# A change to a kernel

A Trainium2 kernel in Tile. Each change is traced through the code before it is run; then its result is given, and at the end why.

## The inputs

The reference program's inputs, by name, type and shape:

~~~text
x: float32 [2708, 128]
adj: float32 [2708, 2708]
L0_gnn_W: float32 [128, 128]
L0_gnn_b: float32 [128]
L1_gnn_W: float32 [128, 128]
L1_gnn_a: float32 [1, 256]
L2_gnn_weight: float32 [128, 128]
L2_gnn_bias: float32 [128]
L3_gnn_node_weight: float32 [256, 128]
L3_gnn_node_bias: float32 [128]
L3_gnn_edge_weight: float32 [128, 128]
L3_gnn_edge_bias: float32 [128]
~~~

## The kernel

This version passes the check below. Parts that the changes do not touch are left out, as marked.

~~~python
import itertools
import math
from contextlib import ExitStack, contextmanager, nullcontext
import concourse.bass as bass
import concourse.tile as tile
from concourse import mybir
from concourse.masks import make_identity
from concourse._compat import with_exitstack
F32 = mybir.dt.float32
F16 = mybir.dt.float16
BF16 = mybir.dt.bfloat16
F32R = mybir.dt.float32r
I32 = mybir.dt.int32
AF = mybir.ActivationFunctionType
ALU = mybir.AluOpType
AX = mybir.AxisListType
N = 2708
F = 128
P = 128
NT = (N + P - 1) // P
NP = NT * P
BW = 512
NB = (N + BW - 1) // BW
KH = NT // 2
HALF = N // 2
SAMPLES = (1, 2, 3)
NS = len(SAMPLES) * P
CAP = 126
FIRST = NS // P
GM = 26
SENTINEL = 1.0e29
EMPTY = -1.0e5
RC_MAX = 10.0
MAXNORM = 1.0 - 0.004
MIN_NORM = 1e-15
MIN_NORM2 = 1e-30
LN_EPS = 1e-5
ATANH_MAX = 0.5 * math.log((1.0 + MAXNORM) / (1.0 - MAXNORM))
def rows(t):
    return min(P, N - t * P)
def width(b):
    return min(BW, N - b * BW)
def tiles(b):
    return range(b * (BW // P), min(NT, (b + 1) * (BW // P)))
# ... lines 45 to 62 left out
):
    nc = tc.nc
    const = ctx.enter_context(tc.tile_pool(name="const", bufs=1))
    col = ctx.enter_context(tc.tile_pool(name="col", bufs=1))
    psum = ctx.enter_context(tc.tile_pool(name="psum", bufs=1, space=bass.MemoryType.PSUM))
    ident = const.tile([P, P], F32, tag="ident", name="ident")
    make_identity(nc, ident)
    ones = const.tile([P, P], F32, tag="ones", name="ones")
    nc.gpsimd.memset(ones, 1.0)
    mean_w = const.tile([P, P], F32, tag="mean_w", name="mean_w")
    nc.gpsimd.memset(mean_w, 1.0 / F)
    centre_w = const.tile([P, P], F32, tag="centre_w", name="centre_w")
    nc.gpsimd.tensor_sub(centre_w, ident, mean_w)
    eps_c = const.tile([P, 1], F32, tag="eps", name="eps_c")
    nc.gpsimd.memset(eps_c, LN_EPS)
    one_c = const.tile([P, 1], F32, tag="one", name="one_c")
    nc.gpsimd.memset(one_c, 1.0)
    ones_b = const.tile([P, P], BF16, tag="ones_b", name="ones_b")
    nc.gpsimd.memset(ones_b, 1.0)
    upper = const.tile([P, P], BF16, tag="upper", name="upper")
# ... lines 83 to 86 left out
    iota_i = const.tile([P, P], I32, tag="iota_i", name="iota_i")
    def iota(name, n, base, step, channel, dt=F32):
        nc.gpsimd.iota(iota_i[:, :n], pattern=[[step, n]], base=base, channel_multiplier=channel)
        t = const.tile([P, n], dt, tag=name, name=name)
        nc.gpsimd.tensor_copy(t, iota_i[:, :n])
        return t
# ... lines 93 to 97 left out
    valid = const.tile([P, NT], F32, tag="valid", name="valid")
    nc.gpsimd.tensor_scalar(valid, node_z, 0.0, None, op0=ALU.is_lt)
    pad_big = const.tile([P, NT], F32, tag="pad_big", name="pad_big")
    nc.gpsimd.tensor_scalar(pad_big, node_z, 0.0, None, op0=ALU.is_ge)
    nc.gpsimd.tensor_scalar(pad_big, pad_big, 1.0e30, None, op0=ALU.mult)
    sel = const.tile([P, 4], BF16, tag="sel", name="sel")
    nc.gpsimd.memset(sel, 0.0)
    behind = const.tile([P, 2], F32, tag="behind", name="behind")
# ... lines 106 to 110 left out
    neg_sum = const.tile([P, NB * NB], F32, tag="neg_sum", name="neg_sum")
    nc.gpsimd.memset(neg_sum, 0.0)
    row_sum = const.tile([P, NT], F32, tag="row_sum", name="row_sum")
    x = const.tile([P, NP], F32, tag="x", name="x")
    nc.gpsimd.memset(x[:, N:], 0.0)
    def load_const(src, shape, name):
        t = const.tile(shape, F32, tag=name, name=name)
        nc.scalar.dma_start(out=t, in_=src)
        return t
# ... lines 120 to 122 left out
    w1ext = const.tile([P, F + 2], F32, tag="w1ext", name="w1ext")
# ... lines 124 to 126 left out
    w2T_s, b2_s, b3n_s, b3e_s = (const.tile([P, F], F32, tag=n, name=n) for n in ("w2T_s", "b2_s", "b3n_s", "b3e_s"))
    w3_s = const.tile([P, 3 * F], F32, tag="w3_s", name="w3_s")
    def load_later():
        nc.scalar.dma_start(out=w2T_s, in_=w2T)
        nc.scalar.dma_start(out=b2_s, in_=b2.partition_broadcast(P))
        nc.scalar.dma_start(out=w3_s[:, :F], in_=w3e)
        nc.scalar.dma_start(out=w3_s[:, F : 2 * F], in_=w3n[:F, :])
        nc.scalar.dma_start(out=w3_s[:, 2 * F :], in_=w3n[F:, :])
        nc.scalar.dma_start(out=b3n_s, in_=b3n.partition_broadcast(P))
        nc.scalar.dma_start(out=b3e_s, in_=b3e.partition_broadcast(P))
    def centre(w, n, name):
        m = const.tile([P, n], F32, tag=name, name=name)
        nc.vector.tensor_reduce(m, w, AX.X, ALU.add)
        nc.vector.tensor_scalar(m, m, 1.0 / F, None, op0=ALU.mult)
        nc.vector.tensor_tensor(w, w, m.unsqueeze(2).to_broadcast([P, n, F]), op=ALU.subtract)
    centre(w0T_s.unsqueeze(1), 1, "w0_m")
    def acc_tile(b, name):
        return psum.tile([P, BW], F32, tag=f"acc{b}", name=name)
    def ps_tile(name):
        return psum.tile([P, BW], F32, tag="ps", name=name, bufs=2)
    pools = {}
    PE, ACT, DVE = mybir.EngineType.PE, mybir.EngineType.Activation, mybir.EngineType.DVE
    latest = {}
    @contextmanager
    def queued(*engines):
        traced = nc.cur_bb.bb.instructions
        n = len(traced)
        with ExitStack() as st:
            for e in engines:
                if e in latest:
                    st.enter_context(tc.issue_after(latest[e]))
            yield
        for i in traced[n:]:
            if i.engine in engines:
                latest[i.engine] = i
    def big_tile(tag, name, node_major=True, bufs=1):
        shape = [P, NT, F] if node_major else [P, NP]
        return pools["big"].tile(shape, F32, tag=tag, name=name, bufs=bufs)
    def bslice(b):
        return slice(b * BW, b * BW + width(b))
    def stream_pool():
        return tc.tile_pool(name="stream", bufs=3)
    def a_row(pool, k):
        t = pool.tile([P, N], F32, tag="as", name=f"as{k}")
        nc.sync.dma_start(out=t[: rows(k), :], in_=adjT[k * P : k * P + rows(k), :])
        return t
    def column_sums(dst, sq, b, w_col):
        for t in tiles(b):
            o = t * P - b * BW
            nc.tensor.matmul(dst[:, t : t + 1], lhsT=sq[:, o : o + P], rhs=w_col, start=True, stop=True)
    def square_block(src, b, name):
        sq = pools["blk"].tile([P, BW], F32, tag="sq", name=name)
        w = width(b)
        if w % P:
            nc.gpsimd.memset(sq[:, w : len(tiles(b)) * P], 0.0)
        nc.scalar.activation(sq[:, :w], src, AF.Square)
        return sq
    def bcast_block(src, b, name):
        ps = ps_tile(name)
        for t in tiles(b):
            o = t * P - b * BW
            nc.tensor.transpose(ps[:, o : o + P], src[:, t : t + 1].to_broadcast([P, P]), ident)
        return ps
    def spread(ps, src, b):
        for i, t in enumerate(tiles(b)):
            nc.tensor.transpose(ps[:, i * P : (i + 1) * P], src[:, i : i + 1].to_broadcast([P, P]), ident)
        return ps
    def group_sums(st, at, sq, b, w_cols):
        for i in range(len(tiles(b))):
            nc.tensor.matmul(
                st[32 * i : 32 * i + 32, at : at + P],
                lhsT=w_cols[:, :32],
                rhs=sq[:, i * P : (i + 1) * P],
                start=True,
                stop=True,
            )
    def three_terms(two, r, rest, term, begun=False):
        n = r.shape[0]
        for i, dst in enumerate((rest, two)):
            src = rest if i else r
            if i or not begun:
                nc.vector.tensor_copy(term, src)
            nc.vector.scalar_tensor_tensor(dst, term, behind[:n, i : i + 1], src, op0=ALU.mult, op1=ALU.add)
    def group_spread(ps, two, b):
        n = 32 * len(tiles(b))
        for i in range(len(tiles(b))):
            nc.tensor.matmul(
                ps[:, i * P : (i + 1) * P],
                lhsT=sel[:n, i : i + 1].to_broadcast([n, P]),
                rhs=two,
                start=True,
                stop=True,
            )
        return ps
    def norm_wide(pv, s, b, out, sq, r):
        w = width(b)
        nc.scalar.activation(sq[:, :w], s, AF.Square)
        nc.tensor.matmul(pv[:, :w], lhsT=mean_w, rhs=sq[:, :w], start=True, stop=True)
        nc.scalar.activation(r[:, :w], pv[:, :w], AF.Sqrt, bias=eps_c)
        nc.vector.reciprocal(r[:, :w], r[:, :w])
        nc.vector.tensor_mul(out, s, r[:, :w])
# ... lines 228 to 241 left out
    def layernorm(s, emit=None):
# ... lines 243 to 250 left out
        rstd = col.tile([P, NT], F32, tag="rstd", name="rstd")
# ... lines 252 to 260 left out
    def c_tile(name, n=NT):
        return col.tile([P, n], F32, tag=name, name=name)
    def clipped_norm(name, src, n=NT):
        t = c_tile(name, n)
        nc.vector.tensor_scalar(t, src, MIN_NORM2, None, op0=ALU.max)
        nc.scalar.activation(t, t, AF.Sqrt)
        return t
    def proj_scale(name, norm, n=NT):
        t = c_tile(name, n)
        nc.vector.tensor_scalar(t, norm, MAXNORM, None, op0=ALU.max)
        nc.vector.reciprocal(t, t)
        nc.vector.tensor_scalar(t, t, MAXNORM, None, op0=ALU.mult)
        return t
# ... lines 274 to 293 left out
    def divided(name, a, b, n=NT):
        t = c_tile(name, n)
        nc.vector.reciprocal(t, b)
        nc.vector.tensor_mul(t, a, t)
        return t
    def multiplied(name, a, b, n=NT):
        t = c_tile(name, n)
        nc.vector.tensor_mul(t, a, b)
        return t
    y = const.tile([P, F], F32, tag="y", name="y")
    y2 = c_tile("y2", 1)
    bsum = const.tile([P, F], F32, tag="bsum", name="bsum")
    w2ext = const.tile([P, F + 1], F32, tag="w2ext", name="w2ext")
    curved = []
    def prepare_rest():
        ysq = const.tile([P, F], F32, tag="ysq", name="ysq")
# ... lines 310 to 324 left out
    def dense_attention(u_sb, xw_d, rc, w_row, w_col):
        with tc.tile_pool(name="l1", bufs=2) as lp, tc.tile_pool(name="slices", bufs=NT) as slp:
# ... lines 327 to 331 left out
            def leaky_exp(t):
                nc.vector.scalar_tensor_tensor(t, t, 0.01, t, op0=ALU.mult, op1=ALU.max)
                nc.scalar.activation(t, t, AF.Exp)
            def prepare(i):
                b, j = steps[i]
                w, jw = width(b), rows(j)
                if j == 0:
# ... lines 339 to 342 left out
                    rb[b] = lp.tile([P, BW], F32, tag="rb", name=f"rb{b}")
# ... lines 344 to 348 left out
                d = lp.tile([P, NT, P], F32, tag="den", name=f"den{i}")
# ... lines 350 to 353 left out
                dt = lp.tile([P, BW], F32, tag="den_t", name=f"den_t{i}")
# ... lines 355 to 357 left out
            def numerator(i):
# ... lines 359 to 362 left out
                for k in range(NT):
                    kw = rows(k)
                    if j == 0:
                        slices[k] = slp.tile([P, BW], F32, tag="sl", name=f"sl{b}_{k}")
# ... lines 367 to 370 left out
                att = lp.tile([P, BW], F32, tag="att", name=f"att{i}")
                inv = lp.tile([P, BW], F32, tag="inv", name=f"inv{i}")
# ... lines 373 to 380 left out
            def aggregate(i, att):
# ... lines 382 to 388 left out
                if j == NT - 1:
                    ut = lp.tile([P, BW], F32, tag="ut", name=f"ut{b}", bufs=1)
# ... lines 391 to 406 left out
    def general_rest(u_sb):
        with stream_pool() as sp, tc.tile_pool(name="l3", bufs=1) as l3:
# ... lines 409 to 432 left out
            def evict_mx(t0, m, ps):
                nc.vector.tensor_copy(mx[:, t0 : t0 + m, :], ps)
                nc.scalar.activation(tmp[:, t0 : t0 + m, :], ps, AF.Square)
# ... lines 436 to 520 left out
            nd = [l3.tile([P, NT, 3, F], BF16, tag=f"nd{n}", name=f"nd{n}") for n in range(n_mask)]
            def evict_p(t0, m, ps):
                nc.vector.tensor_copy(edge[:, t0 : t0 + m, :], ps[:, :, :F])
                for n in range(n_mask):
                    rest = pools["blk"].tile([P, F], F32, tag="rest", name=f"rest{t0}_{n}", bufs=3)
                    for u in range(m):
                        part = ps[:, u, (n + 1) * F : (n + 2) * F]
                        dst = nd[n][:, t0 + u]
                        nc.scalar.copy(dst[:, 0, :], part)
                        nc.vector.tensor_sub(rest, part, dst[:, 0, :])
                        nc.scalar.copy(dst[:, 1, :], rest)
                        nc.vector.tensor_sub(dst[:, 2, :], rest, dst[:, 1, :])
            node_major_products(w3_s, 3 * F, evict_p)
            acc = [acc_tile(b, f"a3_{b}") for b in range(NB)]
            for k in range(NT):
# ... lines 536 to 538 left out
                for n in range(n_mask):
                    m = l3.tile([P, N], BF16, tag=f"mask{n}", name=f"mask{n}_{k}", bufs=1)
                    op = ALU.is_lt if n else ALU.is_gt
                    nc.vector.tensor_scalar(m[:kw, :], at[:kw, :], 0.0, None, op0=op)
                    masks.append(m)
                dg = pools["blk"].tile([P, P], F32, tag="dg", name=f"dg{k}")
# ... lines 545 to 575 left out
    e1_l, e2_l, gj_l, occ_l = (col.tile([P, GM], F32, tag=n, name=n) for n in ("e1_l", "e2_l", "gj_l", "occ_l"))
    inval = col.tile([P, GM], F32, tag="inval", name="inval")
    row_i = col.tile([P, 2, GM], I32, tag="row_i", name="row_i")
    xw_i = col.tile([P, GM], I32, tag="xw_i", name="xw_i")
    flag_i = col.tile([1, 1], I32, tag="flag_i", name="flag_i")
    v = col.tile([P, GM + 1], F32, tag="v", name="v")
    sc = col.tile([P, GM], F32, tag="sc", name="sc")
    bi = col.tile([P, GM], F32, tag="bi", name="bi")
    def group_matrix(dst, g):
        pg = ps_tile(f"gb{g}")
        nc.tensor.transpose(pg[:, :P], gj_l[:, g : g + 1].to_broadcast([P, P]), ident)
        nc.scalar.activation(dst[:, g, 2:], pg[:, 2:P], AF.Relu, scale=sc[:, g : g + 1], bias=bi[:, g : g + 1])
    rc = col.tile([P, NT, 2], F32, tag="rc", name="rc")
    rcl = col.tile([P, 2, NT], F32, tag="rcl", name="rcl")
    cmp_v = col.tile([P, 2, NT], F32, tag="cmp_v", name="cmp_v")
    samples = col.tile([P, NS], F32, tag="samples", name="samples")
    w_first = samples.rearrange("p (g j) -> p g j", j=P)
    counts = col.tile([P, 2, NS], BF16, tag="counts", name="counts")
    nc.gpsimd.memset(counts, 0.0)
    counted = col.tile([P, 2, NT + 1], F32, tag="counted", name="counted")
    nc.gpsimd.memset(counted[:, :, 0:1], 0.0)
    xw = const.tile([P, NT, F], F32, tag="xw", name="xw")
# ... lines 598 to 602 left out
    def prepare_finish():
        pw = ps_tile("pw")
        nc.tensor.matmul(pw[:, :2], lhsT=w1T_s, rhs=a1_s, start=True, stop=True)
        nc.vector.tensor_copy(w1ext[:, F : F + 2], pw[:, :2])
        centre(w1ext[:, :F].unsqueeze(1), 1, "w1_m")
        pb0 = ps_tile("pb0")
        nc.tensor.matmul(pb0[:, :1], lhsT=centre_w, rhs=b0_s, start=True, stop=True)
        nc.vector.tensor_copy(b0_s, pb0[:, :1])
    late = ctx.enter_context(tc.tile_pool(name="late", bufs=1))
    q_b = late.tile([P, NP], F32, tag="q_b", name="q_b")
    ut = late.tile([P, NP], F32, tag="ut", name="ut")
    ctx_keep = ctx.enter_context(ExitStack())
    keep = ctx_keep.enter_context(tc.tile_pool(name="keep", bufs=1))
    keep.tile([P, 2, BW], F32, tag="last", name="last_0", bufs=NB - 1)
# ... lines 617 to 620 left out
        (3, 3): 1, (4, 3): 5,
        (4, 4): 2,
    }
    free_places = [6, 9, 3, 7, 10, 1, 11]
    kept = {}
    fetches = iter([(d, c) for d in range(NB - 2) for c in range(NB)])
    waiting, held = [], {}
    def fetch_next():
        while True:
            if not waiting:
                waiting.extend(itertools.islice(fetches, 1))
            if not waiting:
                return
            d, c = waiting[0]
            if c == NB - 1:
                t = thin_place((0, 1, 2, 0)[d], f"B{d}_{c}")
            elif free_places:
                held.setdefault(d, []).append(free_places.pop(0))
                t = big_place(held[d][-1], f"B{d}_{c}")
            else:
                return
            waiting.pop()
            kept[d, c] = fill_tile(t, d, c)
    e1 = c_tile("e1")
    e2 = c_tile("e2")
    q4 = (N - 4 * BW) // 4
    order = [0, NB - 2, NB - 1, *range(1, NB - 2)]
    steps = iter([(d, i) for d in order for i in range(len(tiles(d)))])
    sums_of = [(c, 0, BW, 32 * c, 0, 0) for c in range(4)]
    sums_of += [(4, i * q4, min(BW, (i + 1) * q4), 32 * i, 1, 0) for i in range(4)]
    sums_of += [(5, 0, width(5), 96, 1, BW - 3 * q4)]
    tot = []
    def whole_sum(n):
        if not tot:
            tot.extend(acc_tile(i, f"t1_{i}") for i in range(2))
        for d, i in itertools.islice(steps, n):
            k = tiles(d)[i]
            kw = rows(k)
            for c, a, b, o, bank, at in sums_of:
                last = nc.tensor.matmul(
                    tot[bank][o : o + 1, at : at + b - a],
                    lhsT=e1[:kw, k : k + 1],
                    rhs=kept[d, c][:kw, i, a:b],
                    start=(k == 0 and at == 0),
                    stop=(d == order[-1] and i == 3),
                    skip_group_check=True,
                )
            if i == len(tiles(d)) - 1:
                if d == NB - 2:
                    free_places.extend([4, 8, 0, 5, 2])
                elif d < NB - 2:
                    free_places.extend(held.pop(d))
                fetch_next()
        return last
    def fill_tile(t, d, c):
        w = width(c)
        k0 = d * BW
        full = width(d) // P
        nc.sync.dma_start(
            out=t[:, :full, :w],
            in_=adjT[k0 : k0 + full * P, bslice(c)].rearrange("(t p) c -> p t c", p=P),
        )
        if full < len(tiles(d)):
            nc.gpsimd.memset(t[:, full, :w], 0.0)
            nc.sync.dma_start(out=t[: N - k0 - full * P, full, :w], in_=adjT[k0 + full * P :, bslice(c)])
        return t
    def big_place(i, name):
        if i == 11:
            return ut[:, : 4 * BW].rearrange("p (t c) -> p t c", c=BW)
        return keep.tile([P, 4, BW], F32, tag=f"place{i}", name=name)
    def thin_place(i, name, nt=4):
        return keep.tile([P, nt, width(NB - 1)], F32, tag=f"thin{i}", name=name)
    with tc.tile_pool(name="tri", bufs=1) as tp:
        z = q_b.rearrange("p (t f) -> p t f", f=F)
        node_major_products(w0T_s, F, lambda t0, m, ps: nc.scalar.copy(z[:, t0 : t0 + m, :], ps))
        dcol = c_tile("dcol")
        nc.gpsimd.memset(row_sum, 0.0)
        acc = [acc_tile(b, f"a0_{b}") for b in range(NB)]
        begun = set()
        def load_tile(d, c):
            name = f"A{d}_{c}"
            if c == NB - 1 and d not in (2, 3):
                t = thin_place(min(d, d % 2 + 2), name, len(tiles(d)))
            elif d < c:
                t = tp.tile([P, 4, BW], F32, tag="up", name=name, bufs=3)
            elif d < NB - 1:
                t = big_place(places[d, c], name)
            else:
                t = keep.tile([P, 2, BW], F32, tag="last", name=name, bufs=NB - 1)
            return fill_tile(t, d, c)
# ... lines 711 to 750 left out
        def unit(c):
            for i, t in enumerate(tiles(c)):
                kw = rows(t)
                if c < NB - 2:
                    own = kept[c, c][:kw, i, i * P : i * P + kw]
                    nc.gpsimd.tensor_add(own, own, ident[:kw, :kw])
                else:
                    nc.tensor.matmul(
                        acc[c][:, i * P : i * P + kw],
# ... lines 760 to 765 left out
        def row_products(c):
            for e in range(c + 1):
                multiply(c, e, kept[c, e])
        def centred(blocks):
            for b in blocks:
                w, cs = width(b), bslice(b)
                xc = ps_tile(f"xc{b}")
                nc.tensor.matmul(xc[:, :w], lhsT=centre_w, rhs=x[:, cs], start=True, stop=True)
                nc.scalar.copy(x[:, cs], xc[:, :w])
        works = {}
        def node_span(c):
            return slice(tiles(c)[0], tiles(c)[-1] + 1)
        def last_products(c, part):
            with queued(PE):
                if part == 0 and c >= NB - 2:
                    unit(c)
                todo = [(d, k) for d in range(NB - 2, NB) if d >= c for k in tiles(d)]
                for d, k in todo[2 * part : 2 * part + 2]:
                    multiply(d, c, kept[d, c], [k])
        def degree_rows(c):
            w = width(c)
            works[c] = tp.tile([P, 4, BW], F32, tag="up", name=f"work{c}", bufs=3)
            with queued(PE):
                pd = spread(ps_tile(f"db{c}"), dcol[:, node_span(c)], c)
            with queued(ACT):
                nc.scalar.copy(works[c][:, 0, :w], pd[:, :w])
        def summed_up(c):
            w, cs = width(c), bslice(c)
            dw, s, sq = (works[c][:, i, :w] for i in range(3))
            with queued(DVE):
                nc.vector.tensor_mul(s, acc[c][:, :w], dw)
                nc.vector.scalar_tensor_tensor(s, s, b0_s, x[:, cs], op0=ALU.add, op1=ALU.add)
            with queued(ACT):
                nc.scalar.activation(sq, s, AF.Square)
        def norm_roots(c):
            w, n = width(c), 32 * len(tiles(c))
            sq, own = works[c][:, 2], works[c][:n, 3]
            pv = acc_tile(c, f"var0_{c}")
            if w % P:
                nc.gpsimd.memset(sq[:, w : len(tiles(c)) * P], 0.0)
            with queued(PE):
                group_sums(pv, 0, sq, c, mean_w)
            r, rest = own[:, :P], own[:, P : 2 * P]
            term, two = (own[:, i * P : (i + 1) * P].bitcast(BF16)[:, :P] for i in (2, 3))
            with queued(ACT):
                nc.scalar.activation(r, pv[:n, :P], AF.Ln, bias=eps_c[:n, :])
                nc.scalar.activation(term, r, AF.Exp, scale=-0.5)
                nc.scalar.activation(r, r, AF.Exp, scale=-0.5)
            with queued(DVE):
                three_terms(two, r, rest, term, True)
            works[c, "r"] = two
        def normed(c):
            w, cs = width(c), bslice(c)
            pr = acc_tile(c, f"rs0_{c}")
            with queued(PE):
                group_spread(pr, works[c, "r"], c)
            with queued(DVE):
                nc.vector.tensor_mul(x[:, cs], works[c][:, 1, :w], pr[:, :w])
        def projected(c):
            ts, span = tiles(c), node_span(c)
            for h, t0 in enumerate(range(ts[0], ts[-1] + 1, 2)):
                px = ps_tile(f"xw{t0}") if h else acc_tile(c, f"xw{t0}")
                with queued(PE):
                    for i in range(2):
                        nc.tensor.matmul(
                            px[:, i * (F + 2) : (i + 1) * (F + 2)],
                            lhsT=x[:, (t0 + i) * P : (t0 + i + 1) * P],
                            rhs=w1ext,
                            start=True,
                            stop=True,
                        )
                pv = px[:, : 2 * (F + 2)].rearrange("p (t f) -> p t f", f=F + 2)
                with queued(ACT):
                    nc.scalar.copy(rc[:, t0 : t0 + 2, :], pv[:, :, F:])
                    nc.scalar.copy(xw[:, t0 : t0 + 2, :], pv[:, :, :F])
            nc.sync.dma_start(
                out=xw_d[ts[0] * P : (ts[-1] + 1) * P, :].rearrange("(t p) f -> p t f", p=P), in_=xw[:, span, :]
            )
        def clamped(c):
            span = node_span(c)
            with queued(DVE):
                nc.vector.tensor_scalar(
                    rcl[:, :, span].rearrange("p i t -> p t i"),
                    rc[:, span, ::-1],
                    RC_MAX,
                    -RC_MAX,
                    op0=ALU.min,
                    op1=ALU.max,
                )
                nc.vector.tensor_copy(cmp_v[:, 0, span], rcl[:, 0, span])
                nc.vector.tensor_scalar(cmp_v[:, 1, span], rcl[:, 1, span], -1.0, None, op0=ALU.mult)
                if c == NB - 1:
                    for i in range(2):
                        nc.vector.tensor_add(cmp_v[:, i, span], cmp_v[:, i, span], pad_big[:, span])
            with queued(ACT):
                nc.scalar.activation(e1[:, span], rcl[:, 0, span], AF.Exp)
            if c == 0:
                ps = ps_tile("samples_ps")
                with queued(PE):
                    for q, t in enumerate(SAMPLES):
                        nc.tensor.transpose(
                            ps[:, q * P : (q + 1) * P], rcl[:, 0, t : t + 1].to_broadcast([P, P]), ident
                        )
                with queued(DVE):
                    nc.vector.tensor_copy(samples, ps[:, :NS])
                    nc.vector.memset(samples[:, 0:1], -SENTINEL)
                    nc.vector.memset(samples[:, 1:2], SENTINEL)
        def count(c, a=0, b=8):
            with queued(DVE):
                for t, i in itertools.islice(itertools.product(tiles(c), range(2)), a, b):
                    nc.vector.scalar_tensor_tensor(
                        counts[:, i, :],
                        samples,
                        cmp_v[:, i, t : t + 1],
                        counts[:, i, :],
                        op0=ALU.is_gt,
                        op1=ALU.add,
                        accum_out=counted[:, i, t + 1 : t + 2],
                    )
        def sum_rows(n):
            with queued(PE):
                return whole_sum(n)
        scaled = None
        below = xw.rearrange("p t f -> p (t f)")[:, : 4 * BW].rearrange("p (t c) -> p t c", c=BW)
        checks = {}
        def check(d, c, t):
            nt, w = len(tiles(d)), width(c)
            with tc.issue_after(rooted[0]) if rooted else nullcontext():
                checks[d, c] = nc.scalar.activation(
                    below[:, :nt, :w],
                    t[:, :nt, :w],
                    AF.Relu,
                    scale=-1.0,
                    accum_out=neg_sum[:, NB * c + d : NB * c + d + 1],
                ).ins
        rooted = []
        for c in range(NB):
            w = width(c)
            part = ut[:, : 4 * BW].rearrange("p (t c) -> p t c", c=BW)
            at = {}
            for d in range(NB):
                at[d] = load_tile(d, c)
                nt = len(tiles(d))
                if d < NB - 2:
                    check(d, c, at[d])
                    if (d, c) == (1, 0):
                        with tc.issue_after(checks[d, c]):
                            load_later()
                if d == 1:
                    with tc.issue_after(scaled) if scaled is not None else nullcontext():
                        nc.vector.tensor_add(part[:, :, :w], at[0][:, :, :w], at[1][:, :, :w])
                elif d > 1:
# ... lines 918 to 930 left out
                row_products(c - 1)
            if c == 2:
                prepare_finish()
        with tc.issue_after(scaled), tc.issue_after(rooted[0]):
            prepare_rest()
        with tc.issue_after(curved[0]):
            latest[ACT] = nc.scalar.preload_act_table_set("natural_log_exp_and_others").ins
        nc.sync.dma_start(out=diag_d, in_=bass.AP(tensor=adjT.tensor, offset=0, ap=[[N + 1, N], [1, 1]]))
        fetch_next()
        degree_rows(0)
        degree_rows(1)
        for c in range(NB - 1):
            for part in range(3):
                last_products(c, part)
                if c and part == 0:
                    norm_roots(c - 1)
                    if c > 1:
                        count(c - 2, 4, 7)
                elif c and part == 1:
                    normed(c - 1)
                    if c > 1:
                        count(c - 2, 7)
            if c:
                projected(c - 1)
                degree_rows(c + 1)
            summed_up(c)
            if c:
                clamped(c - 1)
                count(c - 1, 0, 4 if c < NB - 2 else 1)
        last_products(NB - 1, 0)
        summed_up(NB - 1)
        count(NB - 3, 1, 3)
        norm_roots(NB - 2)
        norm_roots(NB - 1)
        sum_rows(1)
        count(NB - 3, 3, 6)
        normed(NB - 2)
        sum_rows(1)
        normed(NB - 1)
        count(NB - 3, 6)
        projected(NB - 2)
        projected(NB - 1)
        sum_rows(2)
        clamped(NB - 2)
        count(NB - 2)
        clamped(NB - 1)
        count(NB - 1)
    carry0 = xw.rearrange("p t f -> p (t f)")[0:2, :]
    nc.gpsimd.memset(carry0, 0.0)
    with ctx_keep:
        with queued(ACT):
            nc.scalar.activation(e2, rcl[:, 0, :], AF.Exp, scale=0.01)
        with tc.tile_pool(name="sort", bufs=1) as st_p:
            def srt(shape, name, dt=F32, bufs=1, tag=None):
                return st_p.tile(shape, dt, tag=tag or name, name=name, bufs=bufs)
            lim = srt([P, 2, len(SAMPLES)], "lim")
            prev = srt([P, 2, len(SAMPLES)], "prev")
            below_s = [acc_tile(4 + i, f"below{i}") for i in range(2)]
            with queued(PE):
                nc.tensor.matmul(below_s[0][:, :NS], lhsT=ones_b, rhs=counts[:, 0, :], start=True, stop=True)
            for i in range(2):
                if i:
                    nc.tensor.matmul(below_s[i][:, :NS], lhsT=ones_b, rhs=counts[:, i, :], start=True, stop=True)
                for q in range(len(SAMPLES)):
                    nc.tensor.matmul(
                        below_s[i][:, NS + q : NS + q + 1],
                        lhsT=counts[:, i, q * P : (q + 1) * P],
                        rhs=ones_b[:, 0:1],
                        start=True,
                        stop=True,
                    )
            for i in range(2):
                nc.vector.tensor_scalar(
                    lim[:, i, :], below_s[i][:, NS : NS + len(SAMPLES)], float(-CAP), None, op0=ALU.add
                )
                for q in range(len(SAMPLES)):
                    junk = srt([P, NS], f"jp{i}_{q}", F16, 2, "jk")
                    nc.vector.tensor_scalar(
                        junk,
                        below_s[i][:, :NS],
                        lim[:, i, q : q + 1],
                        None,
                        op0=ALU.is_lt,
                        op1=ALU.add,
                        accum_out=prev[:, i, q : q + 1],
                    )
            nc.vector.tensor_tensor(prev[:, 0, :], prev[:, 0, :], prev[:, 1, :], op=ALU.max)
            prev_ps = ps_tile("prev_ps")
            sum_rows(2)
            with queued(PE):
                for q in range(len(SAMPLES)):
                    nc.tensor.transpose(
                        prev_ps[:, q * P : (q + 1) * P], prev[:, 0, q : q + 1].to_broadcast([P, P]), ident
                    )
            for b in range(NB):
                w, cs = width(b), bslice(b)
                sum_rows(3 if b < 2 else 1)
                with queued(PE):
                    pr = bcast_block(rcl[:, 0, :], b, f"rb{b}")
                with queued(ACT):
                    nc.scalar.activation(q_b[:, cs], pr[:, :w], AF.Exp, scale=0.99)
            prev_row = srt([P, NS], "prev_row", F16)
            nc.vector.tensor_copy(prev_row, prev_ps[:, :NS])
            nc.vector.memset(v[:, 0:1], 1.0)
            for g in range(GM):
                junk = srt([P, NS], f"jk{g}", F16, 2, "jk")
                nc.vector.tensor_scalar(
                    junk,
                    prev_row,
                    v[:, g : g + 1],
                    None,
                    op0=ALU.is_lt,
                    op1=ALU.add,
                    accum_out=v[:, g + 1 : g + 2],
                )
            terms = srt([P, 3, 2, NT], "terms", BF16)
            rest = srt([P, 2, NT], "rest")
            nc.gpsimd.tensor_copy(terms[:, 0], rcl)
            nc.gpsimd.tensor_sub(rest, rcl, terms[:, 0])
            nc.gpsimd.tensor_copy(terms[:, 1], rest)
            nc.gpsimd.tensor_sub(terms[:, 2], rest, terms[:, 1])
            upto = srt([P, 2, NT], "upto")
            nc.vector.tensor_sub(upto, counted[:, :, :NT], counted[:, :, 1:])
# ... lines 1054 to 1087 left out
                            skip_group_check=True,
                        )
                        for t in range(tb - 1):
                            first = max(t + 1, ta)
                            nc.tensor.matmul(
                                low[i, h][:, (first - ta) * GM : nn],
                                lhsT=ones_b,
                                rhs=oh[i][:, t, :].unsqueeze(1).to_broadcast([P, tb - first, GM]),
                                start=False,
                                stop=(t == tb - 2),
                                skip_group_check=True,
                            )
            lists = []
            for i in range(2):
                for n in range(3):
                    nc.vector.tensor_mul(
                        val[i][:, :, 2 + n, :], oh[i], terms[:, n, i, :].unsqueeze(2).to_broadcast(grid)
                    )
                for h, (ta, tb) in enumerate(((0, t_a), (t_a, NT))):
                    nn = (tb - ta) * GM
                    nc.vector.tensor_mul(
                        pos[i][:, ta:tb, :], low[i, h][:, :nn].rearrange("p (t g) -> p t g", g=GM), oh[i][:, ta:tb, :]
                    )
                nc.vector.tensor_reduce(slot[:, i, :], pos[i], AX.X, ALU.add)
                nc.vector.tensor_scalar(slot[:, i, :], slot[:, i, :], 2.0, None, op0=ALU.add)
                ps = ps_tile(f"list{i}")
                sum_rows(2)
                for t in range(NT):
                    if i == 0 and t in (8, 16):
                        sum_rows(1)
                    ohs = srt([P, P], f"ohs{i}_{t}", BF16, 10, "ohs")
                    nc.vector.tensor_scalar(ohs, iota_b, slot[:, i, t : t + 1], None, op0=ALU.is_equal)
                    with queued(PE):
                        nc.tensor.matmul(
                            ps[:, : 6 * GM],
                            lhsT=ohs,
                            rhs=val[i][:, t, :, :].rearrange("p n g -> p (n g)"),
                            start=(t == 0),
                            stop=(t == NT - 1),
                        )
                lists.append(ps[:, : 6 * GM].rearrange("p (n g) -> p n g", g=GM))
                li = srt([P, 6, GM], f"list_s{i}")
                nc.vector.tensor_copy(li, lists[i])
                node, value, occ = li[:, 0, :], li[:, 2, :], li[:, 5, :]
                nc.vector.scalar_tensor_tensor(node, node, float(P), li[:, 1, :], op0=ALU.mult, op1=ALU.add)
                if i == 0:
                    for h in range(2):
                        fi = srt([P, GM], f"fi{h}", F32, 2, "fi")
                        nc.vector.tensor_scalar(fi, node, 2.0, float(h), op0=ALU.mult, op1=ALU.add)
                        nc.vector.tensor_scalar(row_i[:, h, :], fi, 0.0, float(2 * N - 1), op0=ALU.max, op1=ALU.min)
                else:
                    nc.vector.tensor_scalar(inval, occ, -1.0, 1.0, op0=ALU.mult, op1=ALU.add)
                    nc.vector.scalar_tensor_tensor(node, inval, float(N), node, op0=ALU.mult, op1=ALU.add)
# ... lines 1141 to 1146 left out
                if i == 0:
                    nc.scalar.activation(e1_l, value, AF.Exp)
                    nc.scalar.activation(e2_l, value, AF.Exp, scale=0.01)
                else:
                    nc.scalar.activation(gj_l, value, AF.Exp, scale=0.99)
                    nc.vector.tensor_copy(occ_l, occ)
# ... lines 1153 to 1163 left out
    def fit_nodes():
        nc.gpsimd.tensor_scalar(good, row_sum, 1e-10, None, op0=ALU.is_ge)
        for val, lo, hi in ((row_sum, 0.0, 1e10), (rc[:, :, 0], -RC_MAX, RC_MAX), (rc[:, :, 1], -RC_MAX, RC_MAX)):
            for bound, op in ((lo, ALU.is_ge), (hi, ALU.is_le)):
                nc.gpsimd.tensor_scalar(fits, val, bound, None, op0=op)
                nc.gpsimd.tensor_mul(good, good, fits)
        nc.gpsimd.tensor_mul(good, good, valid)
    gs = c_tile("gs", 1)
    def added_up():
        below0, okb = (c_tile(n, 1) for n in ("below0", "okb"))
        nc.vector.tensor_reduce(below0, neg_sum, AX.X, ALU.add)
        nc.vector.tensor_scalar(below0, below0, 0.0, None, op0=ALU.is_le)
        nc.vector.tensor_scalar(okb, v[:, GM : GM + 1], float(NS), None, op0=ALU.is_equal)
        nc.vector.tensor_mul(okb, okb, below0)
        nc.vector.tensor_scalar(good, good, okb, None, op0=ALU.mult)
        nc.vector.tensor_reduce(gs, good, AX.X, ALU.add)
    def checked():
        gps = ps_tile("gps")
        nc.tensor.matmul(gps[0:1, 0:1], lhsT=gs, rhs=ones[:, 0:1], start=True, stop=True)
        nc.vector.tensor_scalar(flag_i, gps[0:1, 0:1], float(N), None, op0=ALU.not_equal)
    def grouped_attention(u_sb, rows_g):
        adj_h = adjT.rearrange("k (h w) -> (k h) w", h=2)
        chunks = [(0, BW), (BW, 2 * BW), (2 * BW, HALF)]
        with tc.tile_pool(name="main", bufs=1) as mp:
            w_all = mp.tile([P, GM, P], F32, tag="w_all", name="w_all")
            xw_g = mp.tile([P, GM, F], F32, tag="xw_g", name="xw_g")
            gat, att, ln_n, uacc = {}, {}, {}, {}
            num_tags = [("acc3", 1), ("acc4", 1), ("acc5", 1), ("ps", 2), ("ps", 2)]
            def gather(q):
                h, g = divmod(q, GM)
                gat[q] = rows_g[:, q % 4 * HALF : (q % 4 + 1) * HALF]
                got = nc.gpsimd.indirect_dma_start(
                    out=gat[q],
                    out_offset=None,
                    in_=adj_h,
                    in_offset=bass.IndirectOffsetOnAxis(ap=row_i[:, h, g : g + 1], axis=0),
                )
                return got.ins
            def group_xw(g, behind):
                with tc.issue_after(behind):
                    nc.gpsimd.indirect_dma_start(
                        out=xw_g[:, g, :],
                        out_offset=None,
                        in_=xw_d,
                        in_offset=bass.IndirectOffsetOnAxis(ap=xw_i[:, g : g + 1], axis=0),
                    )
            def node_major_u(t, on_act):
                pu = ps_tile(f"pu{t}")
                kw = rows(t)
                nc.tensor.transpose(pu[:, :P], ut[:, t * P : (t + 1) * P], ident)
                dst, src, by = u_sb[:kw, t, :], pu[:kw, :P], e2[:kw, t : t + 1]
                if on_act:
                    nc.scalar.activation(dst, src, AF.Copy, scale=by)
                else:
                    nc.vector.tensor_scalar(dst, src, by, None, op0=ALU.mult)
            def carry(q):
                h0 = q // GM * HALF
                with queued(DVE):
                    nc.vector.tensor_copy(gat[q][0:2, :], carry0[:, h0 : h0 + HALF])
            def numerators(q):
                h, g = divmod(q, GM)
                h0 = h * HALF
                ln_n[q] = mp.tile([P, HALF], F32, tag="ln_n", name=f"ln{q}", bufs=2)
                att[q] = mp.tile([P, HALF], F32, tag="att", name=f"att{q}", bufs=3)
                with queued(DVE):
                    nc.vector.tensor_scalar(
                        att[q], q_b[:, h0 : h0 + HALF], gj_l[:, g : g + 1], 1.0, op0=ALU.mult, op1=ALU.max
                    )
                w = (w_first if g < FIRST else w_all)[:, g, :]
                for c, (ca, cb) in enumerate(chunks):
                    tag, nb = num_tags[(3 * q + c) % 5]
                    num = psum.tile([P, BW], F32, tag=tag, name=f"num{q}_{c}", bufs=nb)
# ... lines 1236 to 1252 left out
            def weighted(q):
                with queued(DVE):
                    nc.vector.tensor_mul(att[q], att[q], ln_n[q])
            def aggregate(q):
# ... lines 1257 to 1268 left out
                if g == GM - 1:
                    for c, (ca, cb) in enumerate(chunks):
                        src, dst = uacc[h][c][:, : cb - ca], ut[:, h * HALF + ca : h * HALF + cb]
                        if c < 2:
                            with queued(ACT):
                                nc.scalar.copy(dst, src)
                        else:
                            with queued(DVE):
                                nc.vector.tensor_copy(dst, src)
# ... lines 1278 to 1322 left out
    def fast_rest(u_sb, pieces, scratch_pool, blk):
        rot = {"n": 0}
        def scratch(name):
            tag, nb = (("acc0", 1), ("ps", 2), ("acc1", 1), ("ps", 2), ("acc2", 1))[rot["n"] % 5]
            rot["n"] += 1
            return psum.tile([P, BW], F32, tag=tag, name=name, bufs=nb)
        def small(name, n):
            return scratch_pool.tile([P, n], F32, tag=name, name=name)
        def tile_span(b):
            return tiles(b)[0], tiles(b)[-1] + 1
        begun = {}
        def product(weights, b, name, upto=NT, fixed=False):
            w = width(b)
            if name not in begun:
                begun[name] = [psum.tile([P, BW], F32, tag=f"acc{3 + b % 3}", name=name), 0, None]
            acc, done, pc = begun[name]
            for k in range(done, upto):
# ... lines 1340 to 1342 left out
                kw = rows(k)
                with queued(PE) if fixed else nullcontext():
                    nc.tensor.matmul(
                        acc[:, :w],
# ... lines 1347 to 1353 left out
        def meanwhile(b, n):
            if b == NB - 1:
                product(h, 0, "a2_0", n, True)
                return queued(PE)
            return nullcontext()
        def feature_sums(sq, b, name, w_col):
            st = scratch(name)
            column_sums_at(st, sq, b, w_col)
            return st
        def column_sums_at(st, sq, b, w_col, at=0):
            for i, t in enumerate(tiles(b)):
                nc.tensor.matmul(
                    st[:, at + i : at + i + 1], lhsT=sq[:, i * P : (i + 1) * P], rhs=w_col, start=True, stop=True
                )
        def group_wide(name, r, b):
            n = 32 * len(tiles(b))
            two, term = (blk.tile([P, P], BF16, tag=t, name=f"{t}_{name}")[:n, :] for t in ("two", "term"))
            three_terms(two, r, blk.tile([P, P], F32, tag="rest3", name=f"rest3_{name}")[:n, :], term)
            return group_spread(scratch(name), two, b)
        def group_roots(name, st, b):
            n = 32 * len(tiles(b))
            r = blk.tile([P, P], F32, tag="gr", name=name)
            nc.scalar.activation(r[:n, :], st[:n, :P], AF.Sqrt, bias=eps_c[:n, :])
            nc.vector.reciprocal(r[:n, :], r[:n, :])
            return r[:n, :]
        def norm_groups(q, s, b, out):
            st = scratch(f"st_{q}{b}")
            group_sums(st, 0, square_block(s, b, f"sq_{q}{b}"), b, mean_w)
            pr = group_wide(f"pr_{q}{b}", group_roots(f"gr_{q}{b}", st, b), b)
            nc.vector.tensor_mul(out, s, pr[:, : width(b)])
# ... lines 1384 to 1401 left out
        sums = scratch_pool.tile([P, 3, NT], F32, tag="sums", name="sums")
        var, mx2, mxy = sums[:, 0, :], sums[:, 1, :], sums[:, 2, :]
        rstd = scratch_pool.tile([P, NT], F32, tag="rstd", name="rstd1")
        mx = q_b.rearrange("p (t f) -> p t f", f=F)
        h = mx
        def after_attention(b, acc):
# ... lines 1408 to 1410 left out
            s = blk.tile([P, BW], F32, tag="s", name=f"s1_{b}")
# ... lines 1412 to 1416 left out
            else:
                sg = scratch(f"sg{b}")
                group_sums(sg, 0, asq, b, mean_w)
                v4 = blk.tile([P, P], F32, tag="v4", name=f"v4_{b}")
# ... lines 1421 to 1445 left out
            for i, t in enumerate(tiles(b)):
                junk = blk.tile([P, F], F32, tag="junk", name=f"junk{t}")
                nc.scalar.activation(junk, mx[:, t, :], AF.Square, accum_out=mx2[:, t : t + 1])
        def hyperbolic(q, ta, tb):
            n = tb - ta
            def T(name):
                return small(f"{name}_{q}", n)
            def stt(o, i0, sc, i1, op0, op1):
                nc.vector.scalar_tensor_tensor(o, i0, sc, i1, op0=op0, op1=op1)
            v, m2, my, r = var[:, ta:tb], mx2[:, ta:tb], mxy[:, ta:tb], rstd[:, ta:tb]
            nr = scratch_pool.tile([P, 2, n], F32, tag=f"nr_{q}", name=f"nr_{q}")
# ... lines 1457 to 1462 left out
            inv = scratch_pool.tile([P, 2, n], F32, tag=f"inv_{q}", name=f"inv_{q}")
# ... lines 1464 to 1507 left out
            for i, t in enumerate(range(ta, tb)):
                yt = blk.tile([P, F], F32, tag="yt", name=f"yt{t}")
# ... lines 1510 to 1517 left out
        node = scratch_pool.tile([P, NT, 2, F], F32R, tag="node", name="node")
        def after_hyperbolic(b, acc):
# ... lines 1520 to 1522 left out
            s = blk.tile([P, BW], F32, tag="s", name=f"s2_{b}")
# ... lines 1524 to 1531 left out
            nr = blk.tile([P, 2 * P], F32, tag="unr", name=f"unr{b}", bufs=1)[: 32 * n]
            inv = blk.tile([P, 2 * P], F32, tag="uinv", name=f"uinv{b}", bufs=1)[: 32 * n]
            g = blk.tile([P, P], F32, tag="ug", name=f"ug{b}", bufs=1)[: 32 * n]
# ... lines 1535 to 1565 left out
        for b in range(NB):
            w, cs = width(b), bslice(b)
            acc = psum.tile([P, BW], F32, tag=f"acc{3 + b % 3}", name=f"a3_{b}")
            for i in range(2):
                pc = pieces(b, i, i == 1)
                for ma, mb in ((0, 6), (6, KH)):
                    mask = scratch_pool.tile([P, 6, BW], F32R, tag="mask", name=f"mask{b}_{i}_{ma}", bufs=2)
                    last = i == 1 and mb == KH
                    mf = mb - 1 if last else mb
                    nc.vector.tensor_scalar(
                        mask[:, : mf - ma, :w], pc[:, ma:mf, :w], 0.0, None, op0=ALU.is_gt
                    )
                    if last:
                        kw = rows(NT - 1)
                        nc.vector.tensor_scalar(
# ... lines 1581 to 1603 left out
            s = blk.tile([P, BW], F32, tag="s", name=f"s3_{b}")
            nc.vector.scalar_tensor_tensor(s[:, :w], x[:, cs], 2.0, acc[:, :w], op0=ALU.mult, op1=ALU.add)
            ob = blk.tile([P, BW], F32, tag="ob", name=f"ob{b}")
            if b == NB - 1:
                norm_wide(scratch(f"var3_{b}"), s[:, :w], b, ob[:, :w], blk.tile([P, BW], F32, tag="sq", name=f"wsq3_{b}"), blk.tile([P, BW], F32, tag="rs", name=f"rs3_{b}"))
            else:
                norm_groups("l3_", s[:, :w], b, ob[:, :w])
            nc.sync.dma_start(out=outT[:, cs], in_=ob[:, :w])
    with tc.tile_pool(name="cb_b", bufs=1) as cb_b, tc.tile_pool(name="cb_a", bufs=2) as cb_a:
        u_sb = xw
        rows_g = cb_b.tile([P, KH, BW], F32, tag="cb", name="rows_g").rearrange("p t c -> p (t c)")
        grouped_attention(u_sb, rows_g)
        with (
            tc.tile_pool(name="rest", bufs=1) as rest_p,
            tc.tile_pool(name="blk2", bufs=2) as blk2,
        ):
            pools["blk"] = blk2
            count = {"n": 0}
            def pieces(b, i, diagonal=False):
                n = count["n"]
                count["n"] += 1
                pool = cb_b if n % 3 == 2 else cb_a
                t = pool.tile([P, KH, BW], F32, tag="cb", name=f"cb{n}")
                w, cs = width(b), bslice(b)
# ... lines 1628 to 1645 left out
    with tc.If(marks["flag"] > 0):
        with tc.tile_pool(name="any", bufs=1) as any_p, tc.tile_pool(name="blk", bufs=2) as blk:
# ... lines 1648 to 1653 left out
def kernel(**inputs):
# ... lines 1655 to 1677 left out
    for name, v in laid.items():
        v = _np.ascontiguousarray(v)
        arrays[f"in_{name}_dram"] = v
        args.append(nc.dram_tensor(f"in_{name}_dram", v.shape, _mybir.dt.from_np(v.dtype), kind="ExternalInput").ap())
    args.append(nc.dram_tensor("out_0_dram", (F, N), _mybir.dt.float32, kind="ExternalOutput").ap())
# ... lines 1683 to 1687 left out
~~~

## The check

Each version is built for the chip and then run in the instruction-level simulator with its race detector on. The run must end, and the outputs must be finite and agree with the reference within bounds. A version can fail by a data race, a semaphore race, a deadlock, NaN or inf, wrong values, a read of memory that it has not written, or a refusal by the build. The simulator fills memory that was never written with NaN and refuses most reads of bytes that still belong to an earlier tile. Tile gives a tile its slot at its first write; tiles of one tag take their slots in the order in which the code first writes them, while other ready work may be reordered; a deadlock over slots is found when the kernel is built.

## Change 1, to the kernel above

~~~diff
--- before.py
+++ after.py
@@ -644,7 +644,7 @@
     e1 = c_tile("e1")
     e2 = c_tile("e2")
     q4 = (N - 4 * BW) // 4
-    order = [0, NB - 2, NB - 1, *range(1, NB - 2)]
+    order = [0, 1, NB - 2, NB - 1, *range(2, NB - 2)]
     steps = iter([(d, i) for d in order for i in range(len(tiles(d)))])
     sums_of = [(c, 0, BW, 32 * c, 0, 0) for c in range(4)]
     sums_of += [(4, i * q4, min(BW, (i + 1) * q4), 32 * i, 1, 0) for i in range(4)]
@@ -657,7 +657,7 @@
             k = tiles(d)[i]
             kw = rows(k)
             for c, a, b, o, bank, at in sums_of:
-                last = nc.tensor.matmul(
+                nc.tensor.matmul(
                     tot[bank][o : o + 1, at : at + b - a],
                     lhsT=e1[:kw, k : k + 1],
                     rhs=kept[d, c][:kw, i, a:b],
@@ -671,7 +671,6 @@
                 elif d < NB - 2:
                     free_places.extend(held.pop(d))
                 fetch_next()
-        return last
     def fill_tile(t, d, c):
         w = width(c)
         k0 = d * BW
@@ -884,7 +883,7 @@
                     )
         def sum_rows(n):
             with queued(PE):
-                return whole_sum(n)
+                whole_sum(n)
         scaled = None
         below = xw.rearrange("p t f -> p (t f)")[:, : 4 * BW].rearrange("p (t c) -> p t c", c=BW)
         checks = {}
@@ -954,6 +953,8 @@
                 projected(c - 1)
                 degree_rows(c + 1)
             summed_up(c)
+            if c in (NB - 3, NB - 2):
+                sum_rows(2)
             if c:
                 clamped(c - 1)
                 count(c - 1, 0, 4 if c < NB - 2 else 1)
@@ -962,7 +963,7 @@
         count(NB - 3, 1, 3)
         norm_roots(NB - 2)
         norm_roots(NB - 1)
-        sum_rows(1)
+        sum_rows(2)
         count(NB - 3, 3, 6)
         normed(NB - 2)
         sum_rows(1)
@@ -1016,7 +1017,7 @@
                     )
             nc.vector.tensor_tensor(prev[:, 0, :], prev[:, 0, :], prev[:, 1, :], op=ALU.max)
             prev_ps = ps_tile("prev_ps")
-            sum_rows(2)
+            sum_rows(1)
             with queued(PE):
                 for q in range(len(SAMPLES)):
                     nc.tensor.transpose(
@@ -1024,7 +1025,7 @@
                     )
             for b in range(NB):
                 w, cs = width(b), bslice(b)
-                sum_rows(3 if b < 2 else 1)
+                sum_rows(2 if b < 4 else 0)
                 with queued(PE):
                     pr = bcast_block(rcl[:, 0, :], b, f"rb{b}")
                 with queued(ACT):
@@ -1111,7 +1112,7 @@
                 nc.vector.tensor_reduce(slot[:, i, :], pos[i], AX.X, ALU.add)
                 nc.vector.tensor_scalar(slot[:, i, :], slot[:, i, :], 2.0, None, op0=ALU.add)
                 ps = ps_tile(f"list{i}")
-                sum_rows(2)
+                sum_rows(2 if i == 0 else 0)
                 for t in range(NT):
                     if i == 0 and t in (8, 16):
                         sum_rows(1)
~~~

### Trace

1. The diff, hunk by hunk.
 - (a) `order` becomes `[0, 1, NB - 2, NB - 1, *range(2, NB - 2)]`. It steers which `kept[d, c]` and which `e1` column each `whole_sum` step reads, and when `free_places` refills.
 - (b) `last =` and `return last` go from `whole_sum`, and `return` goes from `sum_rows`.
 - (c) New `sum_rows(2)` at c = NB-3 and NB-2, after `summed_up(c)` and before `clamped(c - 1)`. It touches the PSUM tags `acc0` and `acc1` through `tot`.
 - (d) `sum_rows(1)` after `norm_roots(NB - 1)` becomes `sum_rows(2)`.
 - (e) `sum_rows(2)` after `prev_ps` becomes `sum_rows(1)`.
 - (f) In the b loop, `3 if b < 2 else 1` becomes `2 if b < 4 else 0`.
 - (g) In the list loop, `sum_rows(2)` becomes `2 if i == 0 else 0`.

2. Constants. N = 2708 gives NT = 22 and NB = ceil(2708/512) = 6. `tiles(d)` has 4 entries for d = 0..4, and `tiles(5)` = 20, 21. The new order is 0, 1, 4, 5, 2, 3. Step indices are: 0-3 for d=0, 4-7 for d=1, 8-11 for d=4 (k = 16..19), 12-13 for d=5, 14-17 for d=2, 18-21 for d=3.

3. Does the number of steps still come to 22? Before: 1+1+2 in the tri part, 2, then 3+3+1+1+1+1 = 10, then 2+2 for the lists and 2 for t = 8 and 16, which is 22. After: 2+2 in the c loop, 2+1+2 after it, 1, then 8, then 2+0, then 2, which is 22. No step is lost, and `stop=(d == order[-1] and i == 3)` still lands on d=3, i=3, the last step.

4. Hunk (b). The printed calls of `sum_rows` discard its result. With n = 0 the islice loop is empty and `last` is no longer returned unbound. An empty `queued(PE)` records nothing. This closes on `for i in traced[n:]`.

5. Hunk (c), PSUM. Are `acc0` and `acc1` still wanted when `tot` is first made, at c=3? `norm_roots(1)`, `normed(1)` and `projected(1)` use `acc_tile(1, ...)` at c=2. At c=3 the same functions take `acc2`, and `summed_up(3)` reads `acc[3]`. Later c-values take `acc3`, `acc4` and `acc5`. The last printed holder of `acc1` is an `xw4` tile, emptied by the two `nc.scalar.copy` lines of `projected(1)`. So both slots can be handed over.

6. Accumulation flags. The first step has k=0, so `start=(k == 0 and at == 0)` fires once for each of the four quadrants of both banks. Row 96 of bank 1 gets columns 0..16 from c=4, then 17..164 from c=5 with start False. The Trainium skill's PSUM page says a first matmul clears the bits of the whole bank in the quadrants written, and a later one without the flag overwrites where the bit is clear. The single clear comes first, so reordering the later d-values does no harm.

7. Places under the new order. The first `fetch_next()` gives (0,0)..(0,4) places 6,9,3,7,10, (0,5) `thin0`, (1,0) place 1 and (1,1) place 11. After index 3, at c=4, held[0] returns: (1,2)=6, (1,3)=9, (1,4)=3, (1,5)=`thin1`, (2,0)=7, (2,1)=10. So all six `kept[1, c]` exist before d=1 is summed, and every later `held.pop` finds its key.

8. After index 7: (2,2)=1, (2,3)=11, (2,4)=6, then (2,5) goes to `thin2`. `load_tile` put A4_5 in place min(4, 4 % 2 + 2) = 2, also `thin2`. Its reader is the d=4 sum, which now comes after B2_5 is traced. Is that a slot cycle? B2_5's DMA waits for the release of A4_5, which waits for the d=4 matmuls. Those matmuls read `kept[4, c]` and `e1`, never B2_5, and B2_5 is first read at d=2, behind d=4 on the PE chain. The printed lines show no cycle, since the DMA may be scheduled later than its place in the code.

9. Who writes `e1` for each step? The only printed writer is `nc.scalar.activation(e1[:, span], rcl[:, 0, span], AF.Exp)` in `clamped(c)`. The c loop runs 0..4 and calls `clamped(c - 1)` for c = 1..4, so it writes columns 0..15 only. Columns 16..19 come from `clamped(NB - 2)` and 20..21 from `clamped(NB - 1)`, both after the loop.

10. Early trips. At c=3 `sum_rows(2)` takes indices 0 and 1 (columns 0, 1), and at c=4 indices 2 and 3. `clamped(0)` wrote these at c=1. After `norm_roots(NB - 1)` come indices 4 and 5 (columns 4, 5), and between `normed(4)` and `normed(5)` index 6 (column 6). `clamped(1)` wrote these at c=2.

11. Last call inside the tri block: `projected(NB - 1)`, `sum_rows(2)`, `clamped(NB - 2)`. Seven steps are consumed, so this call takes indices 7 and 8. Index 7 is d=1, k=7, written. Index 8 is d=4, i=0, k=16. Its matmuls use `lhsT=e1[:kw, k : k + 1]`, that is `e1[:128, 16:17]`. `clamped(4)` is traced only after this call.

12. Could another line fill column 16 first? `e1 = c_tile("e1")` is a plain tile of the `col` pool with bufs=1, and no printed memset reaches it. The tile has its slot from `clamped(0)`, but column 16 holds nothing. `rc` and `rcl` are separate tiles. Dependencies follow traced order, so the later activation is a write after this read and cannot be moved before it. In the old counts the tri part took only 1+1+2 = 4 steps, all d=0, so this column was read only after `clamped`.

13. Consequence. The matmul at k=16 takes never-written bytes as its stationary operand in all nine of its pieces, and whatever they hold is added into both banks of `tot`. The simulator fills such bytes with NaN, so the sum is poisoned unless the read itself is reported.

14. Hunks (e), (f), (g). By then both `clamped(4)` and `clamped(5)` have been traced, so indices 9..21 find their columns. `sum_rows(0)` is a no-op. B3_5 in `thin0` follows B0_5, whose reads ended at index 3.

15. Weighing. The `thin2` overlap is only a possible slot wait with no cycle. The read of `e1[:, 16]` before its only printed writer is certain on every schedule. The forecast is a failure by a read of unwritten memory, with NaN as the symptom if it is caught later.

Verdict before the run: it reads memory that it has not written, or goes out of bounds (chance of passing: 4 in 100).

### Result

The version read memory that it had not written, or went out of bounds.

~~~text
RuntimeError: Attempt to read data for sbuf tensor e1_182 (id: 61) accessed memory that's uninitialized
~~~

## Trying a fix

Steps 11 to 13 found it: `e1_182` is the tile `e1`, and step index 8 reads its column 16 before `clamped(NB - 2)` fills columns 16 to 19. A repair has to trace that activation first; moving one call does so and keeps every count of the change.

~~~diff
--- before.py
+++ after.py
@@ -972,6 +972,6 @@
         projected(NB - 2)
         projected(NB - 1)
+        clamped(NB - 2)
         sum_rows(2)
-        clamped(NB - 2)
         count(NB - 2)
         clamped(NB - 1)
~~~

Index 8 now follows the activation that writes columns 16 to 19, and indices 12 and 13 still follow `clamped(NB - 1)`. The total stays 22. `clamped(NB - 2)` needs nothing from these sums, so no cycle is added. What remains is the `thin2` wait: `B2_5` must wait for the reads of `A4_5`, and those do not need `B2_5`. Wrong values hidden by the first fault are possible but look unlikely. Chance of passing: 86 in 100.

The patched version passed the check.

The run confirms that the moved call passes; the patched version was not run on a chip. The patch cures the fault and keeps all of the change's counts. PE order stays as it was, since `clamped(NB - 2)` traces no PE work, but index 8 now waits for its activation, and the `below_s` matmul queued behind it waits too. The `thin2` wait brought no failure in this run. No other place needs mending.

## Why change 1 failed

The rule comes from the code and the message: a column must be written before a matmul loads it, and Tile takes that order from the code, so a write traced after its read stays after it on every schedule. The passing kernel consumed only 1+1+2 = 4 steps there, all of d=0. A chip (not run) would multiply with whatever bytes lay there and add the product into both banks of `tot`, so it would be harmed too.

The trace in hindsight. Step 11 decided it, with the missing writer supplied by steps 9 and 12. The totals of 22 before and after, the place numbers of steps 7 and 8 and the nine pieces of step 13 recount correctly. The message settles the alternative left in steps 13 and 15: the read itself was refused, before any NaN was reported. The `thin2` doubt of step 8 stands in the patched version too, where the fetch of B2_5 is still traced after index 7 and before the d=4 sums, whose reads of A4_5 its DMA must await; that version built and passed, so the slot wait closes no cycle. Step 8 rested partly on the unseen assignment of `kept[4, 5]` in left-out lines.

To carry over. When a change reorders an iterator or moves its consuming calls, list the index each call takes and check that the column it reads, here of `e1`, has been written by an earlier call. A correct grand total of steps does not show this.
